# A change to a kernel

A Trainium2 kernel in raw Bass. Each change is traced through the code before it is run; then its result is given, and at the end why.

## The inputs

From the reference program:

~~~python
kernel_name = 'mk_gnn_ffn_d2_gnn_r8_d41df2'
~~~

The reference program's inputs, by name, type and shape:

~~~text
x: float32 [6250, 256]
src: int32 [100000]
dst: int32 [100000]
edge_weight: float32 [100000]
L0_gnn_W0: float32 [256, 256]
L0_gnn_as0: float32 [4, 64]
L0_gnn_ad0: float32 [4, 64]
L0_gnn_b0: float32 [256]
L0_gnn_W1: float32 [256, 256]
L0_gnn_as1: float32 [4, 64]
L0_gnn_ad1: float32 [4, 64]
L0_gnn_b1: float32 [256]
L0_gnn_W2: float32 [256, 256]
L0_gnn_as2: float32 [4, 64]
L0_gnn_ad2: float32 [4, 64]
L0_gnn_b2: float32 [256]
L0_ffn_Wr: float32 [256, 8]
L0_ffn_W1s: float32 [256, 1024]
L0_ffn_b1s: float32 [1024]
L0_ffn_W2s: float32 [1024, 256]
L0_ffn_b2s: float32 [256]
L0_ffn_W1p: float32 [8, 256, 1024]
L0_ffn_b1p: float32 [8, 1024]
L0_ffn_W2p: float32 [8, 1024, 256]
L0_ffn_b2p: float32 [8, 256]
L1_gnn_W1: float32 [256, 256]
L1_gnn_b1: float32 [256]
L1_gnn_W2: float32 [256, 256]
L1_gnn_b2: float32 [256]
L1_ffn_sW1: float32 [256, 256]
L1_ffn_sb1: float32 [256]
L1_ffn_sW2: float32 [256, 128]
L1_ffn_sb2: float32 [128]
L1_ffn_sW3: float32 [128, 256]
L1_ffn_sb3: float32 [256]
L1_ffn_eW1: float32 [4, 256, 128]
L1_ffn_eb1: float32 [4, 128]
L1_ffn_eW2: float32 [4, 128, 64]
L1_ffn_eb2: float32 [4, 64]
L1_ffn_eW3: float32 [4, 64, 256]
L1_ffn_eb3: float32 [4, 256]
L1_ffn_gW: float32 [256, 4]
L1_ffn_gb: float32 [4]
~~~

## The kernel

This version passes the check below. Parts that the changes do not touch are left out, as marked.

~~~python
from contextlib import ExitStack
import numpy as np
import concourse.bass as bass
from concourse import mybir
F32 = mybir.dt.float32
I32 = mybir.dt.int32
U32 = mybir.dt.uint32
BF16 = mybir.dt.bfloat16
ALU = mybir.AluOpType
ACT = mybir.ActivationFunctionType
AX = mybir.AxisListType
P = 128
D = 256
NN = 6250
NE = 100000
NT = -(-NN // P)
NP = NT * P
EC = -(-NE // P)
EP = EC * P
H = 4
HD = D // H
# ... lines 22 to 24 left out
FAR = 1 << 22
TROWS = EC + 2
GMAX = 1024
GC = GMAX // P
W = 4
GP = 7
GB = W * GP
NG = -(-EC // GB)
# ... lines 33 to 43 left out
RW = D + H
AW = D + 2 * H
HB = H * GB
TB = NG * GB
UT = 7
NB = NT // UT
# ... lines 50 to 55 left out
SHG = -(-NP // GS)
MAXG = SHG + 2 * NP // GS + E0
FT0 = F0 // P
class Kit:
    def __init__(self, nc):
        self.nc, self.n = nc, 0
    def stage(self):
        return Stage(self)
class Stage(ExitStack):
    def __init__(self, kit):
        super().__init__()
        self.kit, self.sems = kit, []
    def sb(self, name, shape, dt=F32):
        self.kit.n += 1
        return self.enter_context(self.kit.nc.sbuf_tensor(f"{name}_{self.kit.n}", shape, dt))
    def ps(self, name, shape, dt=F32):
        self.kit.n += 1
        n = int(np.prod(shape[1:]))
        whole = self.enter_context(self.kit.nc.psum_tensor(f"{name}_{self.kit.n}", [P, -(-n // 512) * 512], dt))
        view = whole[0:shape[0], 0:n]
        if len(shape) == 2:
            return view
        names = "abcd"[:len(shape) - 1]
        return view.rearrange(f"p ({' '.join(names)}) -> p {' '.join(names)}", **dict(zip(names, shape[1:])))
    def sem(self, name):
        self.kit.n += 1
        if not self.sems:
            self.callback(self.zero_sems)
        s = self.kit.nc.alloc_semaphore(f"{name}_{self.kit.n}")
        self.sems.append(s)
        return s
    def pool_sem(self, name):
        self.kit.n += 1
        return self.kit.nc.alloc_semaphore(f"{name}_{self.kit.n}")
# ... lines 90 to 93 left out
            def _(pool):
                for s in self.sems:
                    pool.sem_clear(s)
        for s in self.sems:
            nc.release_semaphore(s)
class Chain:
    def __init__(self, eng, sem):
        self.eng, self.sem, self.n = eng, sem, 0
    def link(self, ins):
        self.n += 1
        ins.then_inc(self.sem, 1)
        self.eng.wait_ge(self.sem, self.n)
def ds(start, size=1):
    return bass.ds(start, size)
def constants(nc, kit, c):
    with kit.stage() as st:
# ... lines 110 to 113 left out
        with nc.Block() as block:
            @block.gpsimd
            def _(pool):
                nc.gpsimd.memset(c.ident[:, :], 0.0).then_inc(zeroed, 1)
                nc.gpsimd.memset(c.ones[:, :], 1.0).then_inc(made, 1)
                pool.wait_ge(zeroed, 1)
                nc.gpsimd.affine_select(out=c.ident[:, :], in_=c.ident[:, :], compare_op=ALU.not_equal,
                                        fill=1.0, base=0, pattern=[[-1, P]], channel_multiplier=1
                                        ).then_inc(made, 1)
                nc.gpsimd.iota(iota_i[:, :], pattern=[[1, P + 1]], base=0, channel_multiplier=0
                               ).then_inc(counted, 1)
            @block.vector
            def _(dve):
                dve.wait_ge(counted, 1)
                nc.vector.tensor_copy(c.iota[:, :], iota_i[:, :]).then_inc(made, 1)
def step_tables(nc, kit, c, a):
    with kit.stage() as st:
        sb, ps, sem = st.sb, st.ps, st.sem
        dst_i = sb("dst_i", [P, EC], I32)
        prev_i = sb("prev_i", [P, EC], I32)
        next_i = sb("next_i", [P, EC], I32)
# ... lines 135 to 141 stand in the diff
        grown = sb("grown", [P, NT])
        came = sb("came", [P, NT])
# ... lines 144 to 147 left out
        gnum_i = sb("gnum_i", [P, GC], I32)
        gnum = sb("gnum", [P, GC])
        le = sb("le", [P, NT])
        tn = sb("tn", [P, GC])
# ... lines 152 to 156 left out
        zsp = sb("zsp", [P, EC * 8])
        rows_i = sb("rows_i", [P, GC, P], I32)
        rows_d = sb("rows_d", [P, GC, P], I32)
        rows_w = sb("rows_w", [P, GC, P])
        rows_s = sb("rows_s", [P, GC, P])
# ... lines 162 to 167 stand in the diff
        numbered = sem("numbered")
        table = sem("table")
        filled = sem("filled")
        counted = sem("counted")
        summed = sem("summed")
        chosen = sem("chosen")
        fetched = st.pool_sem("fetched")
        lined = sem("lined")
        cleared = sem("cleared")
        laid = sem("laid")
# ... lines 178 to 184 stand in the diff
                sp.dma_start(dst_i[:, :], a["dst"][1:1 + EP].rearrange("(p j) -> p j", p=P)).then_inc(loaded, 16)
                sp.dma_start(prev_i[:, :], a["dst"][0:EP].rearrange("(p j) -> p j", p=P)).then_inc(loaded, 16)
# ... lines 187 to 192 stand in the diff
                    sp.dma_start(rows[:, 0:ROWC, :], of[0:full].rearrange("(k p q) -> p k q", p=P, q=P)
                                 ).then_inc(lined, 16)
# ... lines 195 to 201 stand in the diff
                for f in range(empty.shape[0]):
                    sp.dma_start(empty[f, :, :], zsp[:, 0:width]).then_inc(filled, 16)
                few = (SHG + 2 * NP // GS) * GS
                sp.dma_start(c.slots_out[few:, :].rearrange("(p r) d -> p (r d)", p=P),
                             zsp[:, 0:((MAXG + 1) * GS - few) // P * D]).then_inc(filled, 16)
                sp.wait_ge(filled, (empty.shape[0] + 2) * 16)
            @block.gpsimd
# ... lines 209 to 216 stand in the diff
            @block.vector
            def _(dve):
                ch = Chain(dve, dve_own)
# ... lines 220 to 226 stand in the diff
                ch.link(v.tensor_tensor(c.goes_on[:, :], dst_f[:, :], oth_f[:, :], ALU.is_equal))
                ch.link(v.tensor_scalar(c.pen_fwd[:, :], c.goes_on[:, :], 1.0, BIG, ALU.subtract, ALU.mult))
                ch.link(v.tensor_copy(oth_f[:, :], next_i[:, :]))
                ch.link(v.tensor_tensor(junk[:, :], dst_f[:, :], oth_f[:, :], ALU.is_equal))
                ch.link(v.tensor_scalar(c.pen_bwd[:, :], junk[:, :], 1.0, BIG, ALU.subtract, ALU.mult))
# ... lines 232 to 246 stand in the diff
                ch.link(v.tensor_scalar(gs[:, :], gs[:, :], float(W), None, ALU.mult))
                for k in range(GC):
                    ch.link(v.tensor_scalar(le[:, :], gs[:, :], gnum[:, k:k + 1], None, ALU.is_le, ALU.add,
                                            accum_out=tn[:, k:k + 1]))
# ... lines 251 to 277 left out
                ch.link(v.tensor_scalar(le[:, 0:NT - 1], pair_f[:, 1:NT], un[:, 3:4], None, ALU.is_lt, ALU.add,
                                        accum_out=cols[:, 0:1]))
# ... lines 280 to 282 left out
                ch.link(v.tensor_scalar(le[:, 0:NT - 1], pair_f[:, 1:NT], un[:, 3:4], None, ALU.is_lt, ALU.add,
                                        accum_out=cols[:, 2:3]))
# ... lines 285 to 287 left out
                v.nop().then_inc(unit_col, 1)
                dve.wait_ge(unit_row, 1)
                ch.link(v.tensor_copy(c.steps[:, :], pcol[0:1, P:3 * P]))
# ... lines 291 to 298 stand in the diff
                dve.wait_ge(fetched, GC * 16)
                ch.link(v.tensor_copy(rows_r[:, :, :], rows_d[:, :, :]))
                for k in range(GC):
                    ins = v.tensor_scalar(rows_r[:, k, :], rows_r[:, k, :], tmp[:, k:k + 1], None, ALU.subtract)
                ch.link(ins)
                v.nop().then_inc(laid, 1)
                for b in range(GC // 4):
                    dve.wait_ge(turned, b + 1)
                    for j, to in enumerate((c.idx, c.drel, c.ew)):
                        n = min(to.shape[1] - b * 4 * P, 4 * P)
# ... lines 309 to 318 stand in the diff
                                     start=True, stop=True)
                for j in range(3):
                    ins = nc.tensor.matmul(punit[:, j, :], cols[:, j:j + 1], c.ident[:, :], start=True, stop=True)
                ins.then_inc(unit_row, 1)
                pe.wait_ge(laid, 1)
                for b in range(GC // 4):
                    if b:
                        pe.wait_ge(kept, b)
                    for m, rows in enumerate((rows_s, rows_r, rows_w)):
# ... lines 328 to 413 stand in the diff
def norm_stage(nc, kit, c, a, X, add, outs, want):
    project, turn = want == "project", want != "rows"
    with kit.stage() as st:
        sb, ps, sem = st.sb, st.ps, st.sem
# ... lines 418 to 426 left out
        loaded = st.pool_sem("loaded")
        read = sem("read")
        own = sem("own")
        summed = sem("summed")
        normed = sem("normed")
        turned = sem("turned")
        kept = sem("kept")
        rowed = sem("rowed")
        stored = sem("stored")
        passed = [sem(f"passed{k}") for k in range(4)]
        if project:
# ... lines 438 to 440 left out
            prod = sem("prod")
            hkept = sem("hkept")
            spread = st.pool_sem("spread")
# ... lines 444 to 446 left out
        with nc.Block() as block:
# ... lines 448 to 467 left out
                def _(pool):
                    with pool.Fori(0, NB) as i:
                        pool.wait_ge(read, i + 1)
                        pool.sem_inc(passed[3], 1)
                        pool.dma_start(xin[:, ds((i & 1) * UT, UT), :], a["x"][ds(i * (UT * P), UT * P), :].rearrange(
                            "(k p) d -> p k d", p=P)).then_inc(loaded, 16)
                        pool.wait_ge(loaded, (i + 1) * 16)
                        pool.sem_inc(passed[3], 1)
            if want in ("rows", "both"):
                @block.sync
                def _(sp):
                    with sp.Fori(0, NB) as i:
                        if want == "rows":
                            sp.wait_ge(normed, (i + 1) * UT)
                        else:
                            sp.wait_ge(rowed, i + 2)
                        sp.dma_start(outs["rows"][ds(i * (UT * P), UT * P), :].rearrange("(k p) d -> p k d", p=P),
                                     outs["rows_sb"][:, ds(i * UT, UT), :]).then_inc(stored, 16)
                    sp.wait_ge(stored, 16 * NB)
# ... lines 487 to 499 left out
            def _(dve):
# ... lines 501 to 503 left out
                with dve.Fori(0, NB) as i:
                    o = i * 3
                    tiles = ds(i * UT, UT)
# ... lines 507 to 554 left out
            def _(act):
# ... lines 556 to 558 left out
                def part(i, steps):
                    for k in steps:
# ... lines 561 to 565 left out
                        if k < UT:
# ... lines 567 to 571 left out
                            nc.scalar.activation(to, pT[k % 2][:, :, :], ACT.Copy).then_inc(kept, 1)
                        if project and k:
                            m = k - 1
                            act.wait_ge(prod, i * UT + (m + 1 + UT))
# ... lines 576 to 578 left out
                            nc.scalar.activation(c.logit[:, ds(i * UT + m), :].rearrange("p o d -> p (o d)"),
                                                 pH[m % 2][:, D:D + 2 * H], ACT.Copy).then_inc(hkept, 1)
# ... lines 581 to 593 left out
            if turn:
                @block.tensor
                def _(pe):
                    pe.sem_inc(turned, UT)
                    if project:
                        pe.sem_inc(prod, UT)
                    with pe.Fori(0, NB) as i:
                        for k in range(UT + project):
                            if k < UT:
# ... lines 603 to 608 left out
                                ins.then_inc(turned, 1)
                            if project and k:
# ... lines 611 to 614 left out
                                for h in range(2):
# ... lines 616 to 678 stand in the diff
        none = sb("none", [H, TB * P - EP])
        cut = sb("cut", [1, 2, NG, 1])
        least = sb("least", [HB, 2, NG])
        turned = sb("turned", [NG, 2, HB])
# ... lines 683 to 688 stand in the diff
                for k, pen in enumerate((c.pen_fwd, c.pen_bwd)):
# ... lines 690 to 692 left out
                sp.dma_start(c.d_rows[:, EP:TB * P], none[:, :]).then_inc(loaded, 16)
                sp.wait_ge(stored, 48)
                for k in range(2):
                    at = c.pens[k:k + 1, :].rearrange("o (m e) -> o m e", m=NG)
                    last = k * (GB * P - 1)
# ... lines 698 to 700 left out
                for h in range(H):
                    for k in range(2):
                        sp.dma_start(c.penT[h * GB:(h + 1) * GB, k, :, :],
                                     c.pens[k, :].rearrange("(m b q) -> b m q", b=GB, q=P)).then_inc(loaded, 16)
                sp.wait_ge(kept, 1)
# ... lines 706 to 727 stand in the diff
        sb, ps, sem = st.sb, st.ps, st.sem
# ... lines 729 to 740 left out
        both, gone = sb("both", [P, 2, 2 * H]), sb("gone", [P, 2, H])
# ... lines 742 to 747 left out
        pw = ps("pw", [P, 2, H, GB])
        scale = ps("scale", [P, 2, H])
        landed = [[st.pool_sem(f"landed{h}_{k}") for k in range(2)] for h in range(2)]
        index_put = sem("index_put")
        picked = sem("picked")
        turned, ended, rowed, rkept, carried = sem("turned"), sem("ended"), sem("rowed"), sem("rkept"), sem("carried")
        lowered, exped, firsts, paid = sem("lowered"), sem("exped"), sem("firsts"), sem("paid")
        link = sem("link")
# ... lines 756 to 761 left out
        own = free[:, 0:EC * H].rearrange("p (j h) -> p j h", h=H)
        node = free[:, OWN * AW:OWN * AW + EC * H].rearrange("p (h j) -> p h j", h=H)
# ... lines 764 to 766 left out
        weighed, cleared, summed, kept = sem("weighed"), sem("cleared"), sem("summed"), sem("kept")
        differed, scaled = sem("differed"), sem("scaled")
        passed = [sem(f"passed{k}") for k in range(4)]
# ... lines 770 to 1034 left out
        sb, ps, sem = st.sb, st.ps, st.sem
# ... lines 1036 to 1040 left out
        wps = ps("wps", [P, 2, GB])
# ... lines 1042 to 1050 left out
        summed = sem("summed")
        kept = sem("kept")
        passed = [sem(f"passed{k}") for k in range(4)]
# ... lines 1054 to 1178 left out
        sb, ps, sem = st.sb, st.ps, st.sem
# ... lines 1180 to 1188 left out
        loaded = [sem(f"loaded{i}") for i in range(NB)]
        stored = [sem(f"stored{k}") for k in range(UT)]
        own, fin_made, turned = sem("own"), sem("fin_made"), sem("turned")
        differed, exped = sem("differed"), sem("exped")
        kept, prod, hkept = sem("kept"), sem("prod"), sem("hkept")
        spread = st.pool_sem("spread")
        passed = [sem(f"passed{k}") for k in range(4)]
# ... lines 1196 to 1200 left out
                def _(pool):
                    for t in range(NT):
                        pool.wait_ge(hkept, t + 1 + UT)
                        first_terms(pool, c, t).then_inc(spread, 16)
                    pool.wait_ge(spread, 16 * NT)
# ... lines 1206 to 1252 left out
                def _(sp):
                    for i in range(NB):
                        sp.dma_start(own_row[:, i * UT:(i + 1) * UT, :], table[i * (UT * P):(i + 1) * (UT * P), 0:D]
                                     .rearrange("(k p) d -> p k d", p=P)).then_inc(loaded[i], 16)
                    for i in range(NB):
                        sp.wait_ge(loaded[i], 16)
                @block.scalar
                def _(act):
                    act.wait_ge(differed, 1)
                    nc.scalar.activation(part[:, :, :, :], gone[:, :, :, :], ACT.Exp).then_inc(exped, 1)
# ... lines 1263 to 1323 left out
        sb, ps, sem = st.sb, st.ps, st.sem
# ... lines 1325 to 1328 left out
        junk = sb("junk", [P, D])
        squares = sb("squares", [P, D])
        fin_made, turned, kept = sem("fin_made"), sem("turned"), sem("kept")
        prod, hkept, made, squared = sem("prod"), sem("hkept"), sem("made"), sem("squared")
# ... lines 1333 to 1335 left out
            def _(sp):
                for i in range(NB):
                    sp.dma_start(outs["sbuf"][:, i * UT:(i + 1) * UT, :],
                                 table[i * UT * P:(i + 1) * UT * P, :].rearrange("(k p) d -> p k d", p=P)
                                 ).then_inc(emb_in, 16)
                    sp.wait_ge(emb_in, (i + 1) * 16)
# ... lines 1342 to 1405 left out
        sb, ps, sem = st.sb, st.ps, st.sem
        lt = sb("lt", [E, UT * P])
# ... lines 1408 to 1416 left out
        prod, kept, turned, put, own = sem("prod"), sem("kept"), sem("turned"), sem("put"), sem("own")
        asked, given, passed = sem("asked"), sem("given"), sem("passed")
# ... lines 1419 to 1491 left out
            def _(act):
                act.wait_ge(asked, 1)
                nc.scalar.activation(ex[:, :, :], ex[:, :, :], ACT.Exp).then_inc(given, 1)
                act.wait_ge(asked, 2)
                nc.scalar.activation(dd[:, :, :], dd[:, :, :], ACT.Exp).then_inc(given, 1)
                if gbias is not None:
                    act.wait_ge(asked, 3)
                    nc.scalar.activation(w2[:, :, :], w2[:, :, :], ACT.Exp).then_inc(given, 1)
def assign_slots(nc, kit, c, pick, slot_i, group_i):
    with kit.stage() as st:
        sb, ps, sem = st.sb, st.ps, st.sem
        row_i, row = sb("row_i", [P, 1], I32), sb("row", [P, 1])
        before = sb("before", [P, P])
        one = sb("one", [P, NT])
        hit = [sb(f"hit{j}", [P, NT, E0]) for j in range(2)]
        both = sb("both", [P, NT, E0])
# ... lines 1508 to 1516 left out
        numbered, own, ready, summed = sem("numbered"), sem("own"), sem("ready"), sem("summed")
        with nc.Block() as block:
            @block.gpsimd
            def _(pool):
                nc.gpsimd.iota(row_i[:, :], pattern=[[0, 1]], base=0, channel_multiplier=1).then_inc(numbered, 1)
            @block.tensor
            def _(pe):
                pe.wait_ge(ready, 1)
                nc.tensor.matmul(pre[:, :], before[:, :], tot[:, :], start=True, stop=True)
                nc.tensor.matmul(cnt[:, :], c.ones[:, :], tot[:, :], start=True, stop=True).then_inc(summed, 1)
# ... lines 1527 to 1563 left out
        sb, ps, sem = st.sb, st.ps, st.sem
# ... lines 1565 to 1574 left out
        w_loaded = [st.pool_sem(f"w_loaded{b}") for b in range(2)]
        put = st.pool_sem("put")
        got = sem("got")
        turned = sem("turned")
# ... lines 1579 to 1584 left out
        done = sem("done")
        passed = [sem(f"passed{k}") for k in range(5)]
# ... lines 1587 to 1617 left out
                def load(g):
                    sp.wait_ge(turned, g + 1)
                    sp.dma_start(xg[:, :, :], slots_in[ds(g * GS, GS), :].rearrange("(k p) d -> p k d", p=P)
                                 ).then_inc(got, 16)
# ... lines 1622 to 1714 left out
def combine(nc, kit, c, slot_i, w1, w2, slots_out, X, emb, table):
    R = 4
    with kit.stage() as st:
        sb, sem = st.sb, st.sem
# ... lines 1719 to 1723 left out
        loaded = [sem(f"loaded{k}") for k in range(R)]
        got = [st.pool_sem(f"got{k}") for k in range(R)]
        own, added, varied, rooted = sem("own"), sem("added"), sem("varied"), sem("rooted")
# ... lines 1727 to 1729 left out
            def _(sp):
                for t in range(NT):
                    if t >= R:
                        sp.wait_ge(added, t - R + 1)
                    sp.dma_start(shared[:, t % R, :], slots_out[t * P:(t + 1) * P, :]).then_inc(loaded[t % R], 16)
            @block.gpsimd
            def _(pool):
                for t in range(NT):
                    if t >= R:
                        pool.wait_ge(added, t - R + 1)
                    for j in range(2):
                        pool.indirect_dma_start(routed[:, t % R, j, :], None, slots_out,
                                                bass.IndirectOffsetOnAxis(ap=slot_i[:, t, j:j + 1], axis=0)
                                                ).then_inc(got[t % R], 16)
            @block.scalar
            def _(act):
                for i in range(NB):
                    act.wait_ge(varied, i + 2)
                    nc.scalar.activation(std[:, :], mv[:, :, 1], ACT.Sqrt, bias=eps[:, :]).then_inc(rooted, 1)
                    act.wait_ge(normed, (i + 1) * UT)
                    act.dma_start(table[i * UT * P:(i + 1) * UT * P, :].rearrange("(k p) d -> p k d", p=P),
                                  emb[:, i * UT:(i + 1) * UT, :]).then_inc(stored, 16)
                act.wait_ge(stored, 16 * NB)
# ... lines 1753 to 1784 left out
        sb, ps, sem = st.sb, st.ps, st.sem
# ... lines 1786 to 1795 left out
        loaded, up, bent, down, tmp_made, added, stored = (sem(x) for x in (
            "loaded", "up", "bent", "down", "tmpm", "added", "stored"))
# ... lines 1798 to 1905 left out
def loads(nc, kit, pairs):
    with kit.stage() as st:
        loaded = st.sem("loaded")
        with nc.Block() as block:
            @block.sync
            def _(sp):
                for to, fr in pairs:
                    sp.dma_start(to, fr).then_inc(loaded, 16)
                sp.wait_ge(loaded, 16 * len(pairs))
def program(nc, a, out):
    kit = Kit(nc)
# ... lines 1917 to 1919 left out
    c.t_dst = dram("t_dst", [TROWS, P], I32)
# ... lines 1921 to 1926 left out
    table = [dram(f"table{k}", [NP, RW]) for k in range(2)]
    emb = dram("emb", [NP, D])
    with kit.stage() as whole:
        c.ident, c.ones = whole.sb("ident", [P, P]), whole.sb("ones", [P, P])
        c.iota = whole.sb("iota", [P, P + 1])
        c.idx = whole.sb("idx", [P, IDXC], I32)
        c.ew = whole.sb("ew", [P, NG * GB])
        c.drel = whole.sb("drel", [P, GMAX])
# ... lines 1935 to 1938 left out
        with kit.stage() as gat:
            c.far_i = gat.sb("far_i", [P, P], I32)
            c.first_edge = gat.sb("first_edge", [P, NT], I32)
            c.goes_on = gat.sb("goes_on", [P, EC])
            c.pen_fwd = gat.sb("pen_fwd", [P, EC])
            c.pen_bwd = gat.sb("pen_bwd", [P, EC])
            c.edge_pen = gat.sb("edge_pen", [P, 3])
# ... lines 1946 to 1957 stand in the diff
                attention_pass(nc, kit, c, table[layer % 2], accs)
                c.wp, c.gbias = c.wps[min(layer + 1, 2)], c.gbiases[layer]
                outs = ({"rows": table[(layer + 1) % 2]} if layer < 2
# ... lines 1961 to 2003 left out
def add_into(nc, kit, to, ap):
    with kit.stage() as st:
        done = st.sem("done")
        with nc.Block() as block:
            @block.vector
            def _(dve):
                nc.vector.tensor_tensor(to, to, ap, ALU.add).then_inc(done, 1)
def inverse_norms(nc, kit, s):
    with kit.stage() as st:
        rooted, own = st.sem("rooted"), st.sem("own")
        with nc.Block() as block:
            @block.scalar
            def _(act):
                nc.scalar.activation(s[:, :], s[:, :], ACT.Sqrt).then_inc(rooted, 1)
            @block.vector
            def _(dve):
                dve.wait_ge(rooted, 1)
                nc.vector.tensor_scalar(s[:, :], s[:, :], 1e-12, None, ALU.max).then_inc(own, 1)
                dve.wait_ge(own, 1)
                nc.vector.reciprocal(s[:, :], s[:, :]).then_inc(own, 1)
# ... lines 2024 to 2052 left out
~~~

## The check

Each version is built for the chip and then run in the instruction-level simulator with its race detector on. The run must end, and the outputs must be finite and agree with the reference within bounds. A version can fail by a data race, a semaphore race, a deadlock, NaN or inf, wrong values, a read of memory that it has not written, or a refusal by the build. The simulator fills memory that was never written with NaN and refuses most reads of bytes that still belong to an earlier tile. The race detector takes semaphore waits and drains, with what follows from them, as order. Queue order serves between TensorE's matmuls and transposes, except in the row-tile case below; on another engine it does not order a compute instruction's write after an earlier compute instruction's read, whatever the distance. It also counts as data races, when nothing orders them, two engines on one PSUM bank and 32-partition quadrant, reads included; two matmuls from different row tiles of one tiling mode into one bank and quadrant; and two Pool instructions in which different Q7 cores both read or both write the same 16 partitions, the cores being counted from each operand's start partition. A wait on an engine's compute instruction covers its earlier compute instructions. Most reads of SBUF or PSUM bytes last written under another tensor's name are refused, padding included.

## Change 1, to the kernel above

~~~diff
--- before.py
+++ after.py
@@ -135,7 +135,12 @@
         dst_f = sb("dst_f", [P, EC])
         oth_f = sb("oth_f", [P, EC])
         junk = sb("junk", [P, EC])
-        below = sb("below", [P, NT + 1])
+        last_i, last_f = sb("last_i", [1, EC], I32), sb("last_f", [1, EC])
+        edge_at, sought = sb("edge_at", [P, 1]), sb("sought", [P, 2])
+        sought_i, found_i = sb("sought_i", [P, 1], I32), sb("found_i", [P, P], I32)
+        found_f = sb("found_f", [P, P])
+        parts = sb("parts", [P, 2, NT + 1])
+        plast = ps("plast", [P, 2, 512])
         bound_i = sb("bound_i", [P, NT + 1], I32)
         pair_i = sb("pair_i", [P, NT + 1], I32)
         pair_f = sb("pair_f", [P, NT + 1])
@@ -162,6 +167,7 @@
         rows_r = sb("rows_r", [P, GC, P])
         psum = ps("psum", [P, 3, 4, P])
         pcol = ps("pcol", [P, 512])
+        pbound = ps("pbound", [P, 2, NT + 1])
         punit = ps("punit", [1, 3, P])
         loaded = sem("loaded")
         dve_own = sem("dve_own")
@@ -178,7 +184,9 @@
         turned = sem("turned")
         kept = sem("kept")
         unit_col, unit_row = sem("unit_col"), sem("unit_row")
-        sel = sb("sel", [P, GC, NT])
+        ends_in, ends_f, ends_put, ends_kept = sem("ends_in"), sem("ends_f"), sem("ends_put"), sem("ends_kept")
+        asked = sem("asked")
+        answered = st.pool_sem("answered")
         with nc.Block() as block:
             @block.sync
             def _(sp):
@@ -187,6 +195,10 @@
                 sp.dma_start(next_i[:, :], a["dst"][2:2 + EP].rearrange("(p j) -> p j", p=P)).then_inc(loaded, 16)
                 e = a["dst"][1:1 + EP].rearrange("(t q) -> t q", q=P)
                 sp.dma_start(c.t_dst[0:EC, :], e).then_inc(table, 16)
+                sp.dma_start(last_i[:, :], e[:, P - 1:P].rearrange("t o -> o t"), allow_slow_non_contiguous=True
+                             ).then_inc(ends_in, 16)
+                sp.wait_ge(numbered, 2)
+                sp.dma_start(c.t_dst[EC:TROWS, :], c.far_i[0:TROWS - EC, :]).then_inc(table, 16)
                 sp.wait_ge(cleared, 2)
                 full, tail = ROWC * P * P, ROWR * P
                 for rows, of in ((rows_i, a["src"]), (rows_w, a["edge_weight"])):
@@ -195,7 +207,6 @@
                     sp.dma_start(rows[0:ROWR, ROWC, :], of[full:full + tail].rearrange("(p q) -> p q", q=P)
                                  ).then_inc(lined, 16)
                 sp.wait_ge(numbered, 3)
-                sp.dma_start(c.t_dst[EC:TROWS, :], c.far_i[0:TROWS - EC, :]).then_inc(table, 16)
                 sp.dma_start(c.spread.rearrange("(p j) c -> p (j c)", p=P), zsp[:, 0:EC * H]).then_inc(filled, 16)
                 width = FILL * D
                 empty = c.slots_in[NP:(MAXG + 1) * GS, :].rearrange("(f p r) d -> f p (r d)", p=P, r=FILL)
@@ -209,8 +220,12 @@
             def _(pool):
                 nc.gpsimd.iota(gnum_i[:, :], pattern=[[P, GC]], base=0, channel_multiplier=1).then_inc(numbered, 1)
                 nc.gpsimd.iota(c.far_i[:, :], pattern=[[0, P]], base=FAR, channel_multiplier=0).then_inc(numbered, 1)
+                nc.gpsimd.memset(zsp[:, :], 0.0).then_inc(numbered, 1)
+                pool.wait_ge(asked, 1)
+                pool.wait_ge(table, 2 * 16)
+                pool.indirect_dma_start(found_i[:, :], None, c.t_dst,
+                                        bass.IndirectOffsetOnAxis(ap=sought_i[:, 0:1], axis=0)).then_inc(answered, 16)
                 pool.wait_ge(chosen, 1)
-                pool.wait_ge(table, 2 * 16)
                 for k in range(GC):
                     at = bass.IndirectOffsetOnAxis(ap=te_i[:, k:k + 1], axis=0)
                     pool.indirect_dma_start(rows_d[:, k, :], None, c.t_dst, at).then_inc(fetched, 16)
@@ -220,7 +235,17 @@
                 v = nc.vector
                 v.memset(rows_i[:, ROWC:GC, :], 0.0).then_inc(cleared, 1)
                 v.memset(rows_w[:, ROWC:GC, :], 0.0).then_inc(cleared, 1)
-                v.memset(zsp[:, :], 0.0).then_inc(numbered, 1)
+                dve.wait_ge(ends_in, 16)
+                v.tensor_copy(last_f[:, :], last_i[:, :]).then_inc(ends_f, 1)
+                dve.wait_ge(numbered, 2)
+                ch.link(v.tensor_copy(gnum[:, :], gnum_i[:, :]))
+                ch.link(v.tensor_scalar(edge_at[:, :], gnum[:, 0:1], float(P), None, ALU.mult))
+                v.tensor_scalar(c.node[:, :], c.iota[:, 0:NT], float(P), gnum[:, 0:1], ALU.mult, ALU.add)
+                v.tensor_scalar(c.to_next[:, :], c.iota[:, 1:P + 1], gnum[:, 0:1], None, ALU.is_equal)
+                dve.wait_ge(ends_kept, 2)
+                ch.link(v.tensor_scalar(junk[:, :], c.last[:, :], edge_at[:, :], None, ALU.is_lt, ALU.add,
+                                        accum_out=sought[:, 0:1]))
+                v.tensor_copy(sought_i[:, :], sought[:, 0:1]).then_inc(asked, 1)
                 dve.wait_ge(loaded, 48)
                 ch.link(v.tensor_copy(dst_f[:, :], dst_i[:, :]))
                 ch.link(v.tensor_copy(oth_f[:, :], prev_i[:, :]))
@@ -232,15 +257,19 @@
                 ch.link(v.tensor_reduce(c.edge_pen[:, 0:1], c.goes_on[:, :], AX.X, ALU.min))
                 ch.link(v.tensor_reduce(c.edge_pen[:, 1:2], c.pen_fwd[:, :], AX.X, ALU.min))
                 ch.link(v.tensor_reduce(c.edge_pen[:, 2:3], c.pen_bwd[:, :], AX.X, ALU.min))
-                for n in range(NT + 1):
-                    ch.link(v.tensor_scalar(junk[:, :], dst_f[:, :], float(P * n), None, ALU.is_lt, ALU.add,
-                                            accum_out=below[:, n:n + 1]))
+                dve.wait_ge(answered, 16)
+                ch.link(v.tensor_copy(found_f[:, :], found_i[:, :]))
+                ch.link(v.tensor_scalar(found_f[:, :], found_f[:, :], edge_at[:, :], None, ALU.is_lt, ALU.add,
+                                        accum_out=sought[:, 1:2]))
+                for k in range(2):
+                    ch.link(v.tensor_scalar(parts[:, k, :], c.ident[:, 0:NT + 1], sought[:, k:k + 1], None, ALU.mult))
                 v.nop().then_inc(counted, 1)
-                dve.wait_ge(numbered, 3)
-                ch.link(v.tensor_copy(gnum[:, :], gnum_i[:, :]))
                 ch.link(v.tensor_scalar(group_at[:, :], c.iota[:, 1:NG + 1], float(GP), None, ALU.mult))
                 dve.wait_ge(summed, 1)
-                ch.link(v.tensor_copy(bound_i[:, :], pcol[:, 0:NT + 1]))
+                ch.link(v.tensor_copy(c.bound[:, :, :], pbound[:, :, :]))
+                ch.link(v.scalar_tensor_tensor(out=pair_f[:, :], in0=c.bound[:, 0, :], scalar=float(P),
+                                               in1=c.bound[:, 1, :], op0=ALU.mult, op1=ALU.add))
+                ch.link(v.tensor_copy(bound_i[:, :], pair_f[:, :]))
                 ch.link(v.tensor_scalar(pair_i[:, :], bound_i[:, :], 9, None, ALU.arith_shift_right))
                 ch.link(v.tensor_copy(pair_f[:, :], pair_i[:, :]))
                 ch.link(v.tensor_tensor(gs[:, :], pair_f[:, 0:NT], c.iota[:, 0:NT], ALU.add))
@@ -291,8 +320,6 @@
                 ch.link(v.tensor_copy(c.units[:, 0:3, :], punit[:, :, :]))
                 ch.link(v.memset(c.units[:, 3, 0:1], 0))
                 ch.link(v.tensor_copy(c.units[:, 3, 1:P], c.units[:, 0, 0:P - 1]))
-                for k in range(GC):
-                    v.tensor_scalar(sel[:, k, :], c.iota[:, 0:NT], tn[:, k:k + 1], None, ALU.is_equal)
                 ch.link(v.tensor_scalar(tmp[:, :], tn[:, :], float(P), None, ALU.mult))
                 dve.wait_ge(lined, 4 * 16)
                 ch.link(v.tensor_copy(rows_s[:, :, :], rows_i[:, :, :]))
@@ -309,10 +336,21 @@
                         ins = v.tensor_copy(to[:, b * 4 * P:b * 4 * P + n],
                                             psum[:, j, :, :].rearrange("p a b -> p (a b)")[:, 0:n])
                     ins.then_inc(kept, 1)
+            @block.scalar
+            def _(act):
+                act.wait_ge(ends_put, 1)
+                for j in range(2):
+                    nc.scalar.activation(c.last[:, j * (EC // 2):(j + 1) * (EC // 2)], plast[:, j, 0:EC // 2], ACT.Copy
+                                         ).then_inc(ends_kept, 1)
             @block.tensor
             def _(pe):
+                pe.wait_ge(ends_f, 1)
+                for j in range(2):
+                    ins = nc.tensor.matmul(plast[:, j, 0:EC // 2], c.ones[0:1, :],
+                                           last_f[:, j * (EC // 2):(j + 1) * (EC // 2)], start=True, stop=True)
+                ins.then_inc(ends_put, 1)
                 pe.wait_ge(counted, 1)
-                nc.tensor.matmul(pcol[:, 0:NT + 1], c.ones[:, :], below[:, :], start=True, stop=True).then_inc(summed, 1)
+                nc.tensor.matmul(pbound[:, :, :], c.ones[:, :], parts[:, :, :], start=True, stop=True).then_inc(summed, 1)
                 pe.wait_ge(unit_col, 1)
                 for k in range(2):
                     nc.tensor.matmul(pcol[0:1, (k + 1) * P:(k + 2) * P], cols[:, 3 + k:4 + k], c.ident[:, :],
@@ -328,86 +366,6 @@
                         for k in range(4):
                             ins = nc.tensor.transpose(psum[:, m, k, :], rows[:, 4 * b + k, :], c.ident[:, :])
                     ins.then_inc(turned, 1)
-        step_cols = st.sb("step_cols", [P, GMAX])
-        lt = [st.sb(f"lt{b}", [P, 8, P], BF16) for b in range(2)]
-        ones_h = st.sb("ones_h", [P, 1], BF16)
-        iota_h = st.sb("iota_h", [P, 1, P], BF16)
-        drel_h = st.sb("drel_h", [P, GMAX, 1], BF16)
-        inside = st.sb("inside", [P, GMAX], BF16)
-        tcol = st.sb("tcol", [P, P + 1])
-        at_f = st.sb("at_f", [P, 2, NT])
-        pcnt = [st.ps(f"pcnt{b}", [P, 8]) for b in range(2)]
-        pfirst = psum[:, 0:2, 0, 0:NT]
-        pt = st.ps("pt", [P, P + 1])
-        setup, compared, colsum = st.sem("setup"), st.sem("compared"), st.sem("colsum")
-        moved, own2, tposed = st.sem("moved"), st.sem("own2"), st.sem("tposed")
-        tkept, found = st.sem("tkept"), st.sem("found")
-        passed = [st.sem(f"passed{j}") for j in range(3)]
-        NGB = GMAX // 8
-        with nc.Block() as block:
-            @block.vector
-            def _(dve):
-                v = nc.vector
-                ch = Chain(dve, own2)
-                v.memset(ones_h[:, :], 1.0)
-                v.tensor_copy(drel_h[:, :, 0], c.drel[:, :])
-                v.tensor_scalar(inside[:, :], c.drel[:, :], float(P), None, ALU.is_lt).then_inc(setup, 1)
-                ch.link(v.tensor_copy(iota_h[:, 0, :], c.iota[:, 0:P]))
-                dve.wait_ge(setup, 1)
-                with dve.Fori(0, NGB // 2) as i:
-                    for b in range(2):
-                        dve.wait_ge(colsum, i * 2 + (b + 1))
-                        dve.sem_inc(passed[0], 1)
-                        v.tensor_tensor(lt[b][:, :, :], iota_h[:, :, :].to_broadcast([P, 8, P]),
-                                        drel_h[:, ds(i * 16 + b * 8, 8), :].to_broadcast([P, 8, P]), ALU.is_gt
-                                        ).then_inc(compared, 1)
-                for k in range(GC):
-                    dve.wait_ge(tposed, k + 1)
-                    if k:
-                        dve.wait_ge(found, k)
-                    v.tensor_copy(tcol[:, :], pt[:, :]).then_inc(tkept, 1)
-                dve.wait_ge(found, GC)
-                ch.link(v.tensor_copy(at_f[:, :, :], pfirst[:, :, :]))
-                ch.link(v.tensor_tensor(at_f[:, 1, :], at_f[:, 1, :], at_f[:, 0, :], ALU.is_equal))
-                ch.link(v.tensor_scalar(at_f[:, 1, :], at_f[:, 1, :], float(FAR), None, ALU.mult))
-                ch.link(v.tensor_scalar(pair_f[:, 0:NT], pair_f[:, 0:NT], float(W * P), None, ALU.mult))
-                ch.link(v.tensor_tensor(at_f[:, 0, :], at_f[:, 0, :], pair_f[:, 0:NT], ALU.add))
-                ch.link(v.tensor_tensor(at_f[:, 0, :], at_f[:, 0, :], at_f[:, 1, :], ALU.add))
-                ch.link(v.tensor_copy(c.first_edge[:, :], at_f[:, 0, :]))
-            @block.scalar
-            def _(act):
-                act.sem_inc(moved, 2)
-                with act.Fori(0, NGB // 2) as i:
-                    for b in range(2):
-                        act.wait_ge(colsum, i * 2 + (b + 3))
-                        act.sem_inc(passed[1], 1)
-                        nc.scalar.activation(step_cols[:, ds(i * 16 + b * 8, 8)], pcnt[b][:, :], ACT.Copy
-                                             ).then_inc(moved, 1)
-            @block.tensor
-            def _(pe):
-                pe.wait_ge(setup, 1)
-                pe.sem_inc(colsum, 2)
-                with pe.Fori(0, NGB // 2) as i:
-                    for b in range(2):
-                        pe.wait_ge(compared, i * 2 + (b + 1))
-                        pe.wait_ge(moved, i * 2 + (b + 1))
-                        pe.sem_inc(passed[2], 1)
-                        for k in range(8):
-                            ins = nc.tensor.matmul(pcnt[b][:, k:k + 1], lt[b][:, k, :], ones_h[:, :],
-                                                   start=True, stop=True)
-                        ins.then_inc(colsum, 1)
-                pe.wait_ge(moved, NGB + 2)
-                for k in range(GC):
-                    if k:
-                        pe.wait_ge(tkept, k)
-                    nc.tensor.transpose(pt[:, 0:P], step_cols[:, k * P:(k + 1) * P], c.ident[:, :])
-                    nc.tensor.matmul(pt[:, P:P + 1], inside[:, k * P:(k + 1) * P], ones_h[:, :],
-                                     start=True, stop=True).then_inc(tposed, 1)
-                    pe.wait_ge(tkept, k + 1)
-                    for m in range(2):
-                        ins = nc.tensor.matmul(pfirst[:, m, :], tcol[:, m:m + P], sel[:, k, :],
-                                               start=(k == 0), stop=(k == GC - 1), skip_group_check=True)
-                    ins.then_inc(found, 1)
 def first_terms(pool, c, t):
     return pool.indirect_dma_start(c.spread, bass.IndirectOffsetOnAxis(ap=c.first_edge[:, t:t + 1], axis=0),
                                    c.logit[:, t, H:2 * H], None, bounds_check=EP - 1, oob_is_err=False)
@@ -616,63 +574,8 @@
                                     ins = nc.tensor.matmul(pH[m % 2][:, :], xt[:, m, h, :], c.wp[:, h, :],
                                                            start=(h == 0), stop=(h == 1))
                                 ins.then_inc(prod, 1)
-def attention_weights(nc, kit, c, a):
+def block_tables(nc, kit, c, a):
     L = len(c.wps)
-    with kit.stage() as st:
-        sb, ps, sem = st.sb, st.ps, st.sem
-        avec = sb("avec", [P, L, 2, 2 * H])
-        wt = [sb(f"wt{l}", [P, 2, D]) for l in range(L)]
-        pw = [ps(f"pw{l}", [P, 2, 2, P]) for l in range(L)]
-        pa = [ps(f"pa{l}", [P, 2, 2 * H]) for l in range(L)]
-        loaded = [sem(f"loaded{l}") for l in range(L)]
-        clear, turned, kept, prod, done = sem("clear"), sem("turned"), sem("kept"), sem("prod"), sem("done")
-        with nc.Block() as block:
-            def load(eng, l):
-                eng.dma_start(c.wps[l][:, :, 0:D], a[f"L0_gnn_W{l}"].rearrange("(k p) n -> p k n", p=P)
-                              ).then_inc(loaded[l], 16)
-                eng.dma_start(c.gbiases[l][:, :], a[f"L0_gnn_b{l}"].rearrange("(a n) -> a n", a=1)
-                              .to_broadcast([P, D])).then_inc(loaded[l], 16)
-                eng.wait_ge(clear, 1)
-                for j, s in enumerate((a[f"L0_gnn_as{l}"], a[f"L0_gnn_ad{l}"])):
-                    for h in range(H):
-                        r = h * HD % P
-                        eng.dma_start(avec[r:r + HD, l, h * HD // P, j * H + h:j * H + h + 1],
-                                      s[h, :].rearrange("(n a) -> n a", a=1)).then_inc(loaded[l], 16)
-            @block.sync
-            def _(sp):
-                for l in range(0, L, 2):
-                    load(sp, l)
-            @block.scalar
-            def _(act):
-                for l in range(1, L, 2):
-                    load(act, l)
-            @block.vector
-            def _(dve):
-                nc.vector.memset(avec[:, :, :, :], 0.0).then_inc(clear, 1)
-                for l in range(L):
-                    dve.wait_ge(turned, l + 1)
-                    nc.vector.tensor_copy(wt[l][:, :, :].rearrange("p a (b n) -> p a b n", b=2), pw[l][:, :, :, :]
-                                          ).then_inc(kept, 1)
-                for l in range(L):
-                    dve.wait_ge(prod, l + 1)
-                    nc.vector.tensor_copy(c.wps[l][:, :, D:D + 2 * H], pa[l][:, :, :]).then_inc(done, 1)
-            @block.tensor
-            def _(pe):
-                for l in range(L):
-                    pe.wait_ge(loaded[l], (2 + 2 * H) * 16)
-                    for j in range(2):
-                        for k in range(2):
-                            ins = nc.tensor.transpose(pw[l][:, j, k, :], c.wps[l][:, k, j * P:(j + 1) * P],
-                                                      c.ident[:, :])
-                    ins.then_inc(turned, 1)
-                for l in range(L):
-                    pe.wait_ge(kept, l + 1)
-                    for k in range(2):
-                        for j in range(2):
-                            ins = nc.tensor.matmul(pa[l][:, k, :], wt[l][:, j, k * P:(k + 1) * P], avec[:, l, j, :],
-                                                   start=(j == 0), stop=(j == 1))
-                    ins.then_inc(prod, 1)
-def block_tables(nc, kit, c):
     with kit.stage() as st:
         sb, ps, sem = st.sb, st.ps, st.sem
         far = sb("far", [2, TB * P - EP])
@@ -683,6 +586,23 @@
         pt = ps("pt", [NG, 2, HB])
         filled, stored, cuts, loaded = sem("filled"), sem("stored"), sem("cuts"), sem("loaded")
         reduced, put, kept, bounced = sem("reduced"), sem("put"), sem("kept"), sem("bounced")
+        avec = sb("avec", [P, L, 2, 2 * H])
+        wt = [sb(f"wt{l}", [P, 2, D]) for l in range(L)]
+        pw = [ps(f"pw{l}", [P, 2, 2, P]) for l in range(L)]
+        pa = ps("pa", [P, L, 2, 2 * H])
+        w_loaded = [sem(f"w_loaded{l}") for l in range(L)]
+        clear, w_turned, w_kept, prod, done = sem("clear"), sem("w_turned"), sem("w_kept"), sem("prod"), sem("done")
+        lower = sb("lower", [P, EC])
+        place = sb("place", [P, 2, NT])
+        block_i = sb("block_i", [P, NT], I32)
+        found_i, found_f = sb("found_i", [P, NT, P], I32), sb("found_f", [P, UT, P])
+        smaller = sb("smaller", [P, P])
+        lastrow = sb("lastrow", [1, P])
+        pnext = ps("pnext", [P, 2, NT])
+        alike = sb("alike", [P, 2, NT])
+        first_f = sb("first_f", [P, NT])
+        own, asked, placed, shifted = sem("own"), sem("asked"), sem("placed"), sem("shifted")
+        answered = [st.pool_sem(f"answered{i}") for i in range(NB)]
         with nc.Block() as block:
             @block.sync
             def _(sp):
@@ -706,22 +626,102 @@
                 for k in range(2):
                     sp.dma_start(c.pass_d[:, k, :], turned[:, k, :]).then_inc(bounced, 16)
                 sp.wait_ge(bounced, 32)
+            @block.scalar
+            def _(act):
+                act.wait_ge(clear, 1)
+                for l in range(L):
+                    act.dma_start(c.wps[l][:, :, 0:D], a[f"L0_gnn_W{l}"].rearrange("(k p) n -> p k n", p=P)
+                                  ).then_inc(w_loaded[l], 16)
+                    act.dma_start(c.gbiases[l][:, :], a[f"L0_gnn_b{l}"].rearrange("(a n) -> a n", a=1)
+                                  .to_broadcast([P, D])).then_inc(w_loaded[l], 16)
+                    for j, s in enumerate((a[f"L0_gnn_as{l}"], a[f"L0_gnn_ad{l}"])):
+                        for h in range(H):
+                            r = h * HD % P
+                            act.dma_start(avec[r:r + HD, l, h * HD // P, j * H + h:j * H + h + 1],
+                                          s[h, :].rearrange("(n a) -> n a", a=1)).then_inc(w_loaded[l], 16)
+            @block.gpsimd
+            def _(pool):
+                for i in range(NB):
+                    pool.wait_ge(asked, i + 1)
+                    for t in range(i * UT, (i + 1) * UT):
+                        pool.indirect_dma_start(found_i[:, t, :], None, c.t_dst,
+                                                bass.IndirectOffsetOnAxis(ap=block_i[:, t:t + 1], axis=0)
+                                                ).then_inc(answered[i], 16)
             @block.vector
             def _(dve):
                 v = nc.vector
+                ch = Chain(dve, own)
                 v.memset(far[:, :], -BIG).then_inc(filled, 1)
                 v.memset(none[:, :], 0.0).then_inc(filled, 1)
                 v.memset(cut[:, :, :, :], -BIG).then_inc(filled, 1)
+                v.memset(avec[:, :, :, :], 0.0).then_inc(clear, 1)
+                v.tensor_scalar(lastrow[:, :], c.iota[0:1, 0:P], float(P - 1), None, ALU.is_equal)
+                def search(i):
+                    tiles = slice(i * UT, (i + 1) * UT)
+                    for t in range(i * UT, (i + 1) * UT):
+                        ch.link(v.tensor_scalar(lower[:, :], c.last[:, :], c.node[:, t:t + 1], None, ALU.is_lt, ALU.add,
+                                                accum_out=place[:, 0, t:t + 1]))
+                    v.tensor_copy(block_i[:, tiles], place[:, 0, tiles]).then_inc(asked, 1)
+                def count(i):
+                    dve.wait_ge(answered[i], UT * 16)
+                    ch.link(v.tensor_copy(found_f[:, :, :], found_i[:, i * UT:(i + 1) * UT, :]))
+                    for k in range(UT):
+                        t = i * UT + k
+                        ch.link(v.tensor_scalar(smaller[:, :], found_f[:, k, :], c.node[:, t:t + 1], None, ALU.is_lt,
+                                                ALU.add, accum_out=place[:, 1, t:t + 1]))
+                for i in range(NB):
+                    search(i)
+                    if i == 3:
+                        for l in range(L):
+                            dve.wait_ge(w_turned, l + 1)
+                            v.tensor_copy(wt[l][:, :, :].rearrange("p a (b n) -> p a b n", b=2), pw[l][:, :, :, :]
+                                          ).then_inc(w_kept, 1)
+                    if i == 5:
+                        for l in range(L):
+                            dve.wait_ge(prod, l + 1)
+                            v.tensor_copy(c.wps[l][:, :, D:D + 2 * H], pa[:, l, :, :]).then_inc(done, 1)
+                    if i:
+                        count(i - 1)
                 dve.wait_ge(loaded, 16 * (2 * H + 1))
                 v.tensor_reduce(least[:, :, :], c.penT[:, :, :, :], AX.X, ALU.min).then_inc(reduced, 1)
+                count(NB - 1)
+                v.nop().then_inc(placed, 1)
+                ch.link(v.scalar_tensor_tensor(out=first_f[:, :], in0=place[:, 0, :], scalar=float(P),
+                                               in1=place[:, 1, :], op0=ALU.mult, op1=ALU.add))
                 dve.wait_ge(put, 1)
                 v.tensor_copy(turned[:, :, :], pt[:, :, :]).then_inc(kept, 1)
+                dve.wait_ge(shifted, 1)
+                ch.link(v.tensor_tensor(alike[:, :, :], pnext[:, :, :], place[:, :, :], ALU.is_equal))
+                ch.link(v.tensor_tensor(alike[:, 0, :], alike[:, 0, :], alike[:, 1, :], ALU.mult))
+                ch.link(v.scalar_tensor_tensor(out=first_f[:, :], in0=alike[:, 0, :], scalar=float(FAR),
+                                               in1=first_f[:, :], op0=ALU.mult, op1=ALU.add))
+                ch.link(v.tensor_copy(c.first_edge[:, :], first_f[:, :]))
             @block.tensor
             def _(pe):
+                for l in range(L):
+                    pe.wait_ge(w_loaded[l], (2 + 2 * H) * 16)
+                    for j in range(2):
+                        for k in range(2):
+                            ins = nc.tensor.transpose(pw[l][:, j, k, :], c.wps[l][:, k, j * P:(j + 1) * P],
+                                                      c.ident[:, :])
+                    ins.then_inc(w_turned, 1)
+                for l in range(L):
+                    pe.wait_ge(w_kept, l + 1)
+                    for k in range(2):
+                        for j in range(2):
+                            ins = nc.tensor.matmul(pa[:, l, k, :], wt[l][:, j, k * P:(k + 1) * P], avec[:, l, j, :],
+                                                   start=(j == 0), stop=(j == 1))
+                    ins.then_inc(prod, 1)
                 pe.wait_ge(reduced, 1)
                 for k in range(2):
                     ins = nc.tensor.transpose(pt[:, k, :], least[:, k, :], c.ident[0:HB, 0:HB])
                 ins.then_inc(put, 1)
+                pe.wait_ge(placed, 1)
+                for k in range(2):
+                    nc.tensor.matmul(pnext[:, k, :], c.to_next[:, :], place[:, k, :], start=True, stop=False)
+                    ins = nc.tensor.matmul(pnext[:, k, :], lastrow[:, :], c.bound[0:1, k, 1:NT + 1],
+                                           start=False, stop=True)
+                ins.then_inc(shifted, 1)
 def attention_pass(nc, kit, c, table, accs):
     OWN = -(-EC * H // AW)
     with kit.stage() as st:
@@ -1946,12 +1946,15 @@
             c.wps = [gat.sb(f"wp{l}", [P, 2, D + 2 * H]) for l in range(3)]
             c.gbiases = [gat.sb(f"gbias{l}", [P, D]) for l in range(3)]
             c.logit = gat.sb("logit", [P, NT, 2 * H])
+            c.last = gat.sb("last", [P, EC])
+            c.node = gat.sb("node", [P, NT])
+            c.to_next = gat.sb("to_next", [P, P])
+            c.bound = gat.sb("bound", [P, 2, NT + 1])
             constants(nc, kit, c)
             step_tables(nc, kit, c, a)
             c.penT = gat.sb("penT", [HB, 2, NG, P])
             c.dT = gat.sb("dT", [HB, NG, P])
-            block_tables(nc, kit, c)
-            attention_weights(nc, kit, c, a)
+            block_tables(nc, kit, c, a)
             c.wp = c.wps[0]
             norm_stage(nc, kit, c, a, None, "input", {"rows": table[0]}, "project")
             for layer in range(3):
~~~

### Trace

1. Hunks in order.
- step_tables buffers: `below` goes; `last_i/last_f`, `edge_at`, `sought`, `found_i/f`, `parts`, PSUM `plast` [P,2,512] come.
- PSUM `pbound` added.
- `sel` goes; semaphores `ends_*`, `asked`, `answered` come.
- SP: `last_i` load; the `far_i` DMA moves up behind `numbered` 2.
- Pool: takes the `zsp` memset; new gather on `sought_i`.
- DVE: search over `c.last`; writes `c.node`, `c.to_next`; `parts`; `c.bound`; `sel` loop goes.
- ACT and PE: `plast`, `pbound` work.
- The second Block (histogram, `first_edge`) is removed.
- `attention_weights` is merged into `block_tables`; `pa[l]` becomes one `pa` [P,L,2,8]; new `pnext`, search and count.
- `program`: four new tiles; calls changed.

2. Constants. EC = ceil(100000/128) = 782, EC//2 = 391, NT = 49, UT = 7, NB = 7, L = 3, HB = 4·28 = 112, NG = 28, TROWS = 784.

3. `numbered`. Before, Pool gave two increments and DVE one. Now Pool gives all three: `gnum_i`, `far_i`, `zsp`. Does `wait_ge(numbered, 2)` name definite increments? All come from one engine, and a wait on an engine's compute instruction covers its earlier compute instructions, so value 2 covers both iotas and value 3 the memset. The three write separate tensors from partition 0, so each Q7 core keeps its own 16 partitions. `table` gets two DMAs and Pool waits for the full `2 * 16` before the first gather, which precedes the later gathers on the same queue.

4. step_tables PSUM. `plast` 1024 fp32 = 2 banks, `psum` 1536 = 3, `pcol` 1, `pbound` 100 → 1, `punit` 384 → 1. Total 8 of 8; `pcnt` and `pt` of the removed Block are gone, so it fits exactly. `plast[:, j, 0:391]` starts at column 512·j, one bank each. The chain is `ends_in` 16 → `last_f` → `ends_f` → both matmuls → `ends_put` → ACT copies → `ends_kept` 2. ACT reads `plast` only after both matmuls. `pbound` is read after `summed` 1. `pcol` no longer shares a bank with that read.

5. New DVE neighbours. `edge_at` and `gnum` are linked. `c.node` and `c.to_next` carry no semaphore, but read only linked `gnum` and `c.iota`, and the next `ch.link` covers them. The `junk` write with `accum_out=sought[:, 0:1]` is linked before `sought_i` reads it. `found_f` waits on `answered` 16. `sought[:, 1:2]` is a different column from the one the unlinked `sought_i` copy reads. `parts` is linked before `v.nop().then_inc(counted, 1)`, and the nop stands behind the link's wait.

6. Values in step_tables. Partition p seeks p·128. `sought[p,0]` counts rows whose last entry is smaller, between 0 and 782. Row 782 is a FAR row inside TROWS = 784. `parts` is ident × scalar, and the ones-matmul places partition n's pair in column n for n = 0..49. `128·block + count` equals the old count of `dst < 128n`, provided `dst` is sorted; the input setup is left out. The removed Block's waits (`setup`, `colsum`, `moved`, `tposed`, `found`) were internal to it, and `first_edge` gets a new writer in block_tables.

7. block_tables PSUM. `pt` 224 → 1 bank, `pw[0..2]` 512 each → 3, `pa` 3·2·8 = 48 fp32 → 1, `pnext` 98 → 1. Total 6. `ps` rounds `pa` to `[P, 512]`, one bank. Layer l occupies columns 16l to 16l+15 on all 128 partitions. The old code gave each layer its own bank.

8. `pw[l]`. PE waits for `w_loaded[l]` = 160, which counts 2 + 8 DMAs of 16. DVE reads `pw[l]` after `w_turned` l+1, while PE transposes into `pw[l+1]`, a different bank. The `avec` memset is ordered before the ACT DMAs by `act.wait_ge(clear, 1)`. This part is ordered.

9. `pa`: can DVE read the bank while PE writes it?
- PE, l = 0: `pe.wait_ge(w_kept, 1)`, four matmuls into columns 0–15, `prod` = 1.
- PE, l = 1: waits `w_kept` 2, writes columns 16–31, `prod` = 2.
- PE, l = 2: waits `w_kept` 3, writes columns 32–47, `prod` = 3.
- DVE at `i == 5`, l = 0: `dve.wait_ge(prod, 1)`, then `v.tensor_copy(c.wps[0][:, :, D:D + 2 * H], pa[:, 0, :, :])`.

`prod` 1 covers only layer 0's matmuls. For layers 1 and 2 to be ordered before this read, DVE needs an earlier wait that follows from them. Its earlier waits are `w_turned` 1..3 at `i == 3`, which PE increments before any `pa` matmul, `answered[0..3]` from Pool's gathers, and its own links. Pool waits only on `asked`, which DVE increments. None of these follows from `prod` 2 or 3.

In the other direction, PE's layer 1 and 2 matmuls wait on `w_kept`, incremented at `i == 3`, before the read. No PE wait on `done` appears.

The read of layer 0 and the writes of layers 1 and 2 are therefore unordered, on one bank and all four quadrants. The same holds for the read at `prod` 2 against layer 2's writes. The Trainium skill, in "PSUM — Partial Sum Buffer", states that two engines on one bank and quadrant collide even at disjoint columns. The check counts this as a data race. Two searches lie between `i == 3` and `i == 5`, so PE probably finishes first in time, but the detector takes only waits and drains as order.

10. Accumulation in `pa`. Group (l,k) runs j = 0 with start and j = 1 without, back to back. The next start clears bits only, and the finished data stay, so the sums are right.

11. search and count. `block_i[:, tiles]` is written after the links and signalled by `asked` i+1. Seven gathers bring `answered[i]` to 112 = `UT * 16`. `found_f` is rewritten only after the linked counts. `lastrow` and the memsets are covered by the first link. The `placed` nop follows count(6)'s last link.

12. `pnext`. For each k, a K = 128 matmul starts and a K = 1 matmul adds `c.bound[0:1, k, 1:50]` into partition 127. Both operands start at partition 0, so both lie in row tile 0. `to_next[q,m]` = (m+1 == q) gives the next node's place. DVE reads `pnext` after `shifted` 1. DVE's `pt` read after `put` 1 is on another bank than `pnext`, and PE writes `pt` only before `put`. The SBUF total cannot be formed, because many sizes are left out.

13. Weighing. The banks fit (8 and 6), the semaphore counts match and the values follow the old definition. One fault stands on every schedule: `pa` now shares one bank, and `dve.wait_ge(prod, l + 1)` leaves the reads for l = 0 and 1 unordered with later layers' matmuls. The forecast is a PSUM bank data race in block_tables.

Verdict before the run: it fails with a data race (chance of passing: 10 in 100).

### Result

The version failed with a data race.

~~~text
PsumBankConflict: PSUM bank conflict (core 0): DVE READ(pa_119) and the earlier PE WRITE(pa_119) both use PSUM bank 4, partitions 0-31, and nothing orders them: the earlier instruction is PE instruction #56 and engine DVE is only synchronized with PE instructions through #48.
Prior Instruction I-923 :  PE Matmult out=[dt.float32@pa_119_set+40:[[512, 128], [1, 8]]] in=[dt.float32@avec_112_set+40:[[48, 128], [1, 8]], dt.float32@wt2_115_set+384:[[512, 128], [1, 128]]] start_tensor_calc=False stop_tensor_calc=True tile_size=(128, 128) tile_position=(0, 0)  update:S[prod_126]++1
Current Instruction I-805 : DVE TensorCopy wait:S[prod_126]>=1 out=[dt.float32@wp0_16_set+256:[[528, 128], [264, 2], [1, 8]]] in=[dt.float32@pa_119_set:[[512, 128], [1, 16]]]  update:S[done_127]++1
~~~

## Trying a fix

Step 9 already found this fault. DVE's copy I-805 waits only for `prod_126` >= 1, so it is ordered through PE #48; PE #56 (I-923) writes `pa_119` at offset 40, layer 2's second half, into bank 4. The reads must follow all three layers' `prod` increments.

~~~diff
--- before.py
+++ after.py
@@ -679,5 +679,5 @@
                     if i == 5:
                         for l in range(L):
-                            dve.wait_ge(prod, l + 1)
+                            dve.wait_ge(prod, L)
                             v.tensor_copy(c.wps[l][:, :, D:D + 2 * H], pa[:, l, :, :]).then_inc(done, 1)
                     if i:
~~~

With `L` = 3, `prod` 3 comes from PE's last matmul into `pa`, so every copy at `i == 5` follows all writes to that bank. No deadlock arises: PE reaches 3 once `w_kept` is 3, which DVE supplies at `i == 3`. No buffer, bank or semaphore is added. The other printed PSUM reads wait for the last write to their bank. What remains is a fault hidden by the early stop, perhaps in the searches or in left-out lines. Chance of passing: 88 in 100.

The patched version passed the check.

The run confirms that waiting for all of `prod` orders the copies; the patched version was not run on a chip. The patch cures the fault and keeps the shared bank, giving up only overlap of early `pa` copies with later layers' matmuls. The forecast's "wait for the last write to their bank" is too wide: `psum` is written again for later `b`, held back by `pe.wait_ge(kept, b)`.

## Why change 1 failed

The deciding rule is the check's: two engines on one bank and quadrant, with no wait between them, race. The Trainium skill, in "PSUM — Partial Sum Buffer", agrees. The kernel before the change had the same per-layer wait, protected by one bank per layer.

On a chip an overlap would raise `PSUM_COLLISION` and could corrupt the copied columns of `c.wps`; the DVE searches in between make overlap less likely but order nothing (not run).

The trace in hindsight. Steps 7 and 9 decided it: one bank for `pa`, and `prod` 1 covering only layer 0. The second unordered pair of step 9, the read at `prod` 2 against layer 2's writes, is removed by the same repair; it was not run alone.

Step 6 rested on sorted `dst` with the input setup left out, and step 12 left the SBUF total unformed. The patched version keeps those lines unchanged, so the fit in SBUF and PSUM and the values are settled for the build and the simulator.

To carry over. When a change merges separate PSUM tensors into slices of one tensor, check whether the slices now share a bank. If they do, a per-slice wait alone may no longer suffice: each engine's access, reads included, must be ordered before or after every other engine's access to that bank and quadrant.
